# A change to a kernel

A Trainium2 kernel in raw Bass. Each change is traced through the code before it is run; then its result is given, and at the end why.

## The inputs

The reference program's inputs, by name, type and shape:

~~~text
L0_attn_x: float32 [8, 512, 128]
L0_attn_W_in: float32 [128, 1056]
L0_attn_A_log: float32 [32]
L0_attn_dt_bias: float32 [32]
L0_attn_B_norm_bias: float32 [1, 64]
L0_attn_C_norm_bias: float32 [1, 64]
L0_attn_W_out: float32 [256, 128]
L0_ffn_W_r: float32 [128, 128]
L0_ffn_W_k: float32 [128, 128]
L0_ffn_W_v: float32 [128, 128]
L0_ffn_mu_r: float32 [128]
L0_ffn_mu_k: float32 [128]
~~~

## The kernel

This version passes the check below. Parts that the changes do not touch are left out, as marked.

~~~python
from contextlib import ExitStack
import numpy as np
import concourse.bass as bass
from concourse import mybir
F32 = mybir.dt.float32
F32R = mybir.dt.float32r
I32 = mybir.dt.int32
ALU = mybir.AluOpType
ACT = mybir.ActivationFunctionType
AX_X = mybir.AxisListType.X
B, T, D = 8, 512, 128
L = 64
NC_ = T // L
NQ = B // 2
NT = NC_ * NQ
H, P, R, N = 32, 8, 2, 64
DI = H * P
G3 = R + 1
O_BC, O_Z, O_X, O_S = 0, G3 * N, G3 * N + DI, G3 * N + DI + DI * R
NS = 3 * H
WCOLS = O_S + NS
AK = 8
MAX_A = 68.0 / (0.5 * L / 2)
# ... lines 24 to 39 left out
def constants():
    k, m = np.arange(128)[:, None], np.arange(128)[None, :]
    same, kl, ml = k // L == m // L, k % L, m % L
    mid = L // 2 - 1
    mats = {
        "ident": k == m,
        "centring": (k == m) - 1.0 / D,
        "shift": same & (kl == ml + 1),
        "edge": same & (kl == 0) & (ml == L - 1),
        "masks": np.where(m < L, kl < ml, kl == ml),
# ... lines 50 to 54 left out
        "hot": (kl == m) & (m < L),
# ... lines 56 to 59 left out
def build(nc, x, w_in, a_log, dt_bias, bc_bias, w_out, w_r, w_k, w_v, mu, consts, out, force_general=False):
    ctx = ExitStack()
    with ctx:
        def sb(name, *shape, dt=F32):
            return ctx.enter_context(nc.sbuf_tensor(name, list(shape), dt))
# ... lines 65 to 70 left out
        def wait_past(eng, semaphore, value):
            if not isinstance(value, int) or value > 0:
                eng.wait_ge(semaphore, value)
# ... lines 74 to 78 left out
        x_all = sb("x_all", 128, NT, D)
        xnT_all = sb("xnT_all", 128, NT, 128)
        o_all = sb("o_all", 128, NT, D)
        w_sb = sb("w_sb", 128, WCOLS)
        cm = sb("cm", 128, len(CONSTS), 128)
        wo_sb = sb("wo_sb", 128, 2, D)
        wr_sb = sb("wr_sb", 128, D)
        wk_sb = sb("wk_sb", 128, D)
        wv_sb = sb("wv_sb", 128, D)
        mu_sb = sb("mu_sb", 128, 2)
        one_less_mu = sb("one_less_mu", 128, 2)
# ... lines 90 to 114 left out
        one = sb("one", 128, 1)
        def ps(n):
            return ctx.enter_context(nc.psum_tensor(f"bank{n}", [128, 512], F32))
        bank = [ps(n) for n in range(4)]
# ... lines 119 to 122 left out
        yt_ps, o_ps, fk_ps = bank[3][:, 0:DI], bank[3][:, DI:DI + D], bank[3][:, DI + D:DI + D + H]
        p_ps, scores = bank[4][:, 0:DI], pair[:, :, DI:DI + L]
        y_ps, ffn_ps = (bank[6][:, 0:DI], bank[2][:, 0:DI]), bank[7]
        def ffn_bank(name, u):
            late = {5: (7, 7, 0, 1), 6: (5, 2, 0, 7), 7: (4, 5, 6, 3), 8: (4, 5, 6, 2)}
            return bank[late[u]["tkrv".index(name)]] if u in late else ffn_ps
# ... lines 129 to 144 left out
        TURN_BANKS, SCALAR_BANKS, W_BANKS = (0, 1, 4, 5), (2, 3, 7), (6, 0)
# ... lines 146 to 170 left out
        def half(h):
            return slice(64 * h, 64 * h + 64)
# ... lines 173 to 187 left out
        junk_o = sb("junk_o", 128, D)
# ... lines 189 to 192 left out
        x1 = sb("x1", 128, 2, DI * R)
        xg = sb("xg", 128, 2, DI * R)
        bt = sb("bt", 128, 2, 2, 128)
        sg = sb("sg", 128, 2, R, L)
# ... lines 197 to 204 left out
        yk = sb("yk", 128, DI)
        names = ("x_hi x_lo zbc_ps x_ps bc_ready rotated bc_turned rs_now x_silu z_silu sq_done mse_ready rb_ready w_ready "
                 "zec_ready x1_ready xg_ready t_ps t_sb sg_ps sg_ready p_ps p_added st_ready inter_ps y_ps y_ready ysq_done "
                 "yt_ps yt_sb o_ps o_sb st_zero weights").split()
        S = {n: sem(n) for n in names}
        G = {n: sem("g_" + n) for n in ("oh x1k fk_ps fk_sb s1 y_ps yk p_ps st zero own".split())}
        fst = sb("fst", 128, 4 * NQ, 6)
        fag = sb("fag", 128, 4 * NQ, 2)
        fmo = sb("fmo", 128, 4 * NQ)
        frs = sb("frs", 128, 4 * NQ)
# ... lines 215 to 229 stand in the diff
        s_wo = sem("w_out_centred")
        stored = sem("stored")
        fac_v, fac_p = sem("factors_vector"), sem("factors_pool")
        def valid(c):
            return 0 <= c < NC_
        def tiles_in(c):
            return slice(c * NQ, c * NQ + NQ)
        def lo(u):
            return UNITS[u][0]
        def hi(u):
            return UNITS[u][1] if u >= 0 else 0
        def tiles_in(u):
            return slice(lo(u), hi(u))
        def slot(i):
            return i // NQ % 2 * NQ + i % NQ
        def slots(u):
            return slice(slot(lo(u)), slot(hi(u) - 1) + 1)
        def columns(u):
# ... lines 248 to 253 stand in the diff
            return u - 2 if u < NC_ - 1 else NC_ - 3
        def chunk_of(u):
            return lo(u) // NQ
        def column2(i):
            return i // NQ % 2 * 2 * NQ + i % NQ
        def column3(i):
            return column2(i) + NQ
        rounds = []
        for c in range(2, NC_ + 1):
            rounds.append((column2(lo(c - 2)), column2(lo(c - 2)) + (2 * NQ if c >= 4 else NQ), c - 2, c - 4))
        for u2, u3 in ((7, -1), (8, -1), (-1, 5), (-1, 6), (-1, 7), (-1, 8)):
            first, n = (column2(lo(u2)), n_of(u2)) if u2 >= 0 else (column3(lo(u3)), n_of(u3))
# ... lines 266 to 279 left out
        def _(sp_):
            for c in range(NC_):
                for h in range(2):
                    sp_.dma_start(x_all[64 * h:64 * h + 64, NQ * c:NQ * c + NQ, :],
                                  x.rearrange("(q h) (c l) d -> h c l q d", h=2, l=L)[h, c]).then_inc(s_x[c], 16)
            sp_.dma_start(w_sb[:, 0:O_S], w_in[:, 0:O_S]).then_inc(s_wp, 16)
            sp_.dma_start(cm[:, 2:], consts[:, 256:].rearrange("p (n m) -> p n m", m=128)).then_inc(s_c2, 16)
            for dst, src in ((wo_sb[:], w_out.rearrange("(k p) n -> p k n", p=128)), (wr_sb[:], w_r), (wk_sb[:], w_k),
                             (wv_sb[:], w_v), (mu_sb[:], mu), (bcb_sb[:], bc_bias.partition_broadcast(128))):
                sp_.dma_start(dst, src).then_inc(s_w2, 16)
            def rows(h):
                return out.rearrange("(q h) (c l) d -> h c l q d", h=2, l=L)[h]
# ... lines 292 to 296 left out
            for u in range(NC_ - 1, len(UNITS)):
                sp_.wait_ge(C["outv"], hi(u))
                for h in range(2):
                    sp_.dma_start(rows(h)[NC_ - 1][:, lo(u) % NQ:lo(u) % NQ + n_of(u)],
                                  o_all[64 * h:64 * h + 64, tiles_in(u)]).then_inc(stored, 16)
            sp_.wait_ge(stored, 2 * 16 * len(UNITS))
        @block.gpsimd
        def _(pool):
            pool.dma_start(negA[:], a_log.partition_broadcast(128)).then_inc(s_a, 16)
            pool.dma_start(cm[:, 0:2], consts[:, 0:256].rearrange("p (n m) -> p n m", m=128)).then_inc(s_c, 16)
            pool.dma_start(w_sb[:, O_S:], w_in[:, O_S:]).then_inc(s_w, 16)
            pool.dma_start(dtb_sb[:], dt_bias.partition_broadcast(128)).then_inc(s_dtb, 16)
# ... lines 309 to 315 stand in the diff
                nc.gpsimd.tensor_tensor(rs_all[:, k * AK:k * AK + AK], eps_all[:, k * AK:k * AK + AK], halfn[:, 0:AK],
                                        ALU.pow).then_inc(a_rs, 1)
            def lower_part(n, par):
                pool.wait_ge(S["x_hi"], n + 1)
                if not isinstance(n, int) or n >= 2:
                    pool.wait_ge(S["x_ps"], n - 1)
                    pool.wait_ge(S["zbc_ps"], n - 1)
                nc.gpsimd.tensor_tensor(x_lo[:, par], at(xnT_all, n), x_hi[:, par].bitcast(F32),
                                        ALU.subtract).then_inc(S["x_lo"], 1)
            lower_part(0, 0)
            lower_part(1, 1)
            late_t = slice(SPLIT_AT, NT)
# ... lines 328 to 334 left out
            nc.gpsimd.tensor_scalar(wo_mean[:], wo_mean[:], 1.0 / D, None, ALU.mult).then_inc(s_wo, 1)
# ... lines 336 to 339 left out
            def early(n, par):
# ... lines 341 to 343 left out
                nc.gpsimd.tensor_tensor(mse[:], msb[:, par], of_tile(eps_all, n).broadcast_to([128, R]), ALU.add)\
                    .then_inc(S["mse_ready"], 1)
                pool.wait_ge(S["mse_ready"], n + 1)
                nc.gpsimd.tensor_tensor(rb[:, par], mse[:], halfn[:, 0:R], ALU.pow).then_inc(S["rb_ready"], 1)
            def token_factors(n, par):
# ... lines 349 to 353 left out
                nc.gpsimd.tensor_tensor(wx[:, par].rearrange("p a (h r) -> p (a h) r", r=R),
                                        w2_of(n).unsqueeze(2).broadcast_to([128, 2 * H, R]),
                                        rb[:, par].unsqueeze(1).broadcast_to([128, 2 * H, R]),
                                        ALU.mult).then_inc(S["w_ready"], 1)
            def decayed_z(n, q):
                pool.wait_ge(S["z_silu"], n + 1)
                nc.gpsimd.tensor_tensor(zs[:, q].rearrange("p (h e) -> p h e", e=P),
                                        zs[:, q].rearrange("p (h e) -> p h e", e=P),
                                        at(ec_all, n).unsqueeze(2).broadcast_to([128, H, P]),
                                        ALU.mult).then_inc(S["zec_ready"], 1)
            def state(i, q):
                pool.wait_ge(S["p_added"], i + 1)
                pool.wait_ge(S["inter_ps"], i + 1)
                nc.gpsimd.tensor_tensor(st[:, q].rearrange("p (h e) -> p h e", e=P),
                                        sp[:].rearrange("p (h e) -> p h e", e=P),
                                        at(f_all, i).unsqueeze(2).broadcast_to([128, H, P]),
                                        ALU.mult).then_inc(S["st_ready"], 1)
            def factors(u):
                pool.wait_ge(fac_v, FAC_STEPS * (u + 1))
                nc.gpsimd.tensor_tensor(tokc[:, 7, tiles_in(u)], tokc[:, 6, tiles_in(u)], halfn[:, 0:n_of(u)],
                                        ALU.pow).then_inc(fac_p, 1)
            def rstd(k):
                used, n2, n3 = last_use(k)
                pool.wait_ge(C["mom"], k + 1)
                wait_past(pool, C["norm_bias"], used)
                wait_past(pool, C["normed"], n2)
                wait_past(pool, C["res"], n3)
# ... lines 381 to 393 stand in the diff
                for i in range(lo(u), hi(u))[part]:
                    pool.wait_ge(C["res"], i + 1)
                    nc.gpsimd.tensor_scalar(o_all[:, i], o_all[:, i], fnb[:, column3(i):column3(i) + 1], None,
                                            ALU.add).then_inc(C["outv"], 1)
            def ffn(n):
# ... lines 399 to 405 stand in the diff
            def last_ffn():
                rstd(6)
                carry(6)
                factors(7)
                rstd(7)
                factors(8)
                carry(7)
                rstd(8)
                pool_outputs(4, slice(0, 4))
# ... lines 415 to 441 left out
        def _(act):
            act.wait_ge(s_a, 16)
            nc.scalar.activation(negA[:], negA[:], ACT.Exp).then_inc(s2, 1)
            def copy_in(n, par):
# ... lines 446 to 451 left out
                nc.scalar.activation(x_hi[:, par], at(xnT_all, n), ACT.Copy).then_inc(S["x_hi"], 1)
            def evacuate(n):
                act.wait_ge(a_tr, n + 1)
                nc.scalar.activation(xnT_all[:, 4 * n:4 * n + 4], bank[TURN_BANKS[n % 4]][:], ACT.Copy).then_inc(a_ev, 1)
            def tanh_lam(k):
                act.wait_ge(a_scaled, 2 * (k + 1))
                t = slice(k * AK, k * AK + AK)
                nc.scalar.activation(b_all[:, t], s_all[:, t, H:2 * H], ACT.Tanh, scale=0.5).then_inc(a_tanh, 1)
# ... lines 460 to 464 left out
            nc.scalar.activation(w_s[:], bank[6][:, 0:NS], ACT.Copy).then_inc(s_ws, 1)
# ... lines 466 to 470 left out
            for j in range(2):
                act.wait_ge(s_wc, j + 1)
                nc.scalar.activation(w_hi[:, 480 * j:480 * j + 480], bank[W_BANKS[j]][:, 0:480], ACT.Copy).then_inc(s_whi, 1)
# ... lines 474 to 484 left out
            for j in range(2):
                act.wait_ge(p_cum, 1 + j)
                nc.scalar.activation(ec_all[:, 16 * j:16 * j + 16].rearrange("p t h -> p (t h)"), bank[CUM_BANKS[j]][:],
                                     ACT.Exp, scale=flag[:, 0:1]).then_inc(s2, 1)
                nc.scalar.activation(eg_all[:, 16 * j:16 * j + 16].rearrange("p t h -> p (t h)"), bank[CUM_BANKS[j]][:],
                                     ACT.Exp, scale=flag[:, 1:2]).then_inc(s2, 1)
# ... lines 491 to 497 left out
            def cos_sin(j, t, slots=range(4)):
                act.wait_ge(t_turn[j], TURN_STEPS)
                for slot in slots:
                    src, scale, bias = ((turns, -1.0, halfpi[:, 0:1]), (ang_in, -1.0, 0.0), (ang_in, 1.0, 0.0),
                                        (turns, -1.0, halfpi[:, 0:1]))[slot]
                    nc.scalar.activation(cs_all[:, t, slot * H:slot * H + H], src[:, t], ACT.Sin, scale=scale,
                                         bias=bias).then_inc(s2, 1)
            cos_sin(0, slice(0, NQ))
            def squares(n, par):
# ... lines 507 to 511 left out
                for r in range(R):
                    cols = slice(2 * r * N, (2 * r + 1) * N)
                    nc.scalar.activation(junk[:, cols], bank[0][:, cols], ACT.Square,
                                         scale=float(N) ** -0.5, accum_out=msb[:, par, r:r + 1])
                nc.scalar.activation(junk[:, N:2 * N], bank[0][:, N:2 * N], ACT.Square, scale=float(N) ** -0.5,
                                     accum_out=at(csq_all, n)).then_inc(S["sq_done"], 1)
            def rstd_of(n, par):
                nc.scalar.activation(rsn[:, par:par + 1], of_tile(rs_all, n), ACT.Copy).then_inc(S["rs_now"], 1)
            def x_gate(n, par):
                act.wait_ge(S["rs_now"], n + 1)
                act.wait_ge(S["x_ps"], n + 1)
                nc.scalar.activation(x_ps[:], x_ps[:], ACT.Silu, scale=rsn[:, par:par + 1]).then_inc(S["x_silu"], 1)
            def z_gate(n, q):
# ... lines 525 to 527 left out
                nc.scalar.activation(zs[:, q], bank[0][:, O_Z:O_Z + DI], ACT.Silu, scale=rsn[:, q % 2:q % 2 + 1])\
                    .then_inc(S["z_silu"], 1)
            def turned(n, par):
                act.wait_ge(S["t_ps"], n + 1)
                nc.scalar.activation(bt[:, par].rearrange("p g m -> p (g m)"), t_ps, ACT.Copy).then_inc(S["t_sb"], 1)
            def late_yt(i):
                act.wait_ge(S["yt_ps"], i + 1)
                act.wait_ge(S["o_ps"], i)
                nc.scalar.activation(yt[:].rearrange("p k m -> p (k m)"), yt_ps, ACT.Copy).then_inc(S["yt_sb"], 1)
            def late_ysq(i, par):
                act.wait_ge(S["ysq_done"], i)
                act.wait_ge(S["y_ready"], i + 1)
                nc.scalar.activation(junk_y[:], y[:, par], ACT.Square, scale=float(DI) ** -0.5,
                                     accum_out=at(ysq_all, i)).then_inc(S["ysq_done"], 1)
            def late_o(i):
                act.wait_ge(S["o_ps"], i + 1)
                nc.scalar.activation(at(o_all, i), o_ps, ACT.Copy)
                act.wait_ge(S["o_sb"], i)
                nc.scalar.activation(junk_o[:], o_ps, ACT.Square, scale=float(D) ** -0.5,
                                     accum_out=at(osq_all, i)).then_inc(S["o_sb"], 1)
            def empty_ffn_bank(n):
                c, q = divmod(n, NQ)
                if q == 0 and valid(c - 3):
                    k_relu(c - 3)
                if q == 1 and valid(c - 3):
                    gate_r(c - 3)
                if q == 3 and valid(c - 2):
# ... lines 555 to 572 left out
            def normed(u, part=slice(0, NQ)):
                act.wait_ge(C["norm_bias"], round2(u) + 1)
                wait_past(act, C["tr_ps"], ahead(u) + 1)
                for i in range(lo(u), hi(u))[part]:
                    k = column2(i)
                    nc.scalar.activation(xn2[:, slot(i)], x_all[:, i], ACT.Identity, scale=frs[:, k:k + 1],
                                         bias=fnb[:, k:k + 1]).then_inc(C["normed"], 1)
            def gate_r(u):
                act.wait_ge(C["r_ps"], u + 1)
                wait_past(act, C["f"], hi(ahead(u)))
                nc.scalar.activation(th[:, slots(u)].rearrange("p q d -> p (q d)"), ffn_bank("r", u)[:, 0:n_of(u) * D],
                                     ACT.Tanh, scale=0.5).then_inc(C["th"], 1)
# ... lines 585 to 595 stand in the diff
                nc.scalar.activation(ka[:, columns(u)], ffn_bank("k", u)[:, 0:n_of(u) * 128], ACT.Relu)\
                    .then_inc(C["k_relu"], 1)
            def k_square(u):
                act.wait_ge(C["k_relu"], u + 1)
                nc.scalar.activation(ka[:, columns(u)], ka[:, columns(u)], ACT.Square).then_inc(C["k_act"], 1)
            def outputs(u):
                act.wait_ge(C["norm_bias"], round3(u) + 1)
                act.wait_ge(C["outv"], lo(u))
                for i in range(lo(u), hi(u)):
                    act.wait_ge(C["res"], i + 1)
                    nc.scalar.activation(o_all[:, i], o_all[:, i], ACT.Identity,
                                         bias=fnb[:, column3(i):column3(i) + 1]).then_inc(C["outv"], 1)
            def last_ffn():
                late_o(NT - 2)
                normed(6, slice(0, 2))
                late_yt(NT - 1)
                late_ysq(NT - 1, 1)
                normed(6, slice(2, 4))
                late_o(NT - 1)
                k_relu(5)
# ... lines 616 to 618 left out
                normed(7)
                k_relu(6)
                k_square(6)
                turned_x(7)
                normed(8)
                gate_r(6)
                k_relu(7)
# ... lines 626 to 628 left out
                k_relu(8)
# ... lines 630 to 635 left out
            def ffn(n):
                c, q = divmod(n, NQ)
                if q == 0 and valid(c - 3):
                    k_square(c - 3)
                if q == 1 and valid(c - 2):
                    normed(c - 2)
                if q == 2 and valid(c - 4):
                    outputs(c - 4)
            act.wait_ge(S["st_zero"], 2)
            for n in range(-2, NT):
                step(n, n % NQ)
                ffn(n)
                if n < 0:
                    cos_sin(0, slice(NQ, NT // 2), range(2 * n + 4, 2 * n + 6))
                elif 0 < n < NQ:
                    cos_sin(1, slice(NT // 2, NT), ((0, 1), (2,), (3,))[n - 1])
            last_ffn()
        @block.tensor
        def _(pe):
# ... lines 655 to 657 left out
            def turn_x(n):
                pe.wait_ge(s_x[n], 32)
                wait_past(pe, a_ev, n - 3)
                for t in range(4 * n, 4 * n + 4):
                    mm = nc.tensor.transpose(bank[TURN_BANKS[n % 4]][:, (t % 4) * 128:(t % 4) * 128 + 128], x_all[:, t],
                                             c_("ident"))
                mm.then_inc(a_tr, 1)
            def project_scalars(n):
                pe.wait_ge(a_ev, n + 1)
                wait_past(pe, a_scaled, n - 2)
                for t in range(4 * n, 4 * n + 4):
                    mm = nc.tensor.matmul(bank[SCALAR_BANKS[n % 3]][:, (t % 4) * NS:(t % 4) * NS + NS], xnT_all[:, t], w_s[:],
                                          start=True, stop=True)
                mm.then_inc(a_mm, 1)
# ... lines 672 to 685 left out
            def project_bc(n, par):
# ... lines 687 to 689 left out
                for k, (a, b) in enumerate(parts):
                    mm = nc.tensor.matmul(zbc_ps[:, 0:O_X], a[:, par], b[:, 0:O_X], start=(k == 0), stop=(k == 2))
                mm.then_inc(S["zbc_ps"], 1)
            def project_x(n, par):
# ... lines 694 to 696 left out
                for k, (a, b) in enumerate(parts):
                    mm = nc.tensor.matmul(x_ps[:], a[:, par], b[:, O_X:O_S], start=(k == 0), stop=(k == 2))
                mm.then_inc(S["x_ps"], 1)
# ... lines 700 to 743 left out
            def turn(n, q):
# ... lines 745 to 747 left out
                for k in range(2):
                    mm = nc.tensor.transpose(t_ps[:, 128 * k:128 * k + 128],
                                             turned_bc[:, q, k:k + 2].rearrange("p g n -> p (g n)"), c_("ident"))
                mm.then_inc(S["t_ps"], 1)
            def score(n, par, general):
                pe.wait_ge(S["t_sb"], n + 1)
                pe.wait_ge(S["sg_ready"], n)
                if general:
                    wait_past(pe, G["st"], n * L)
                else:
                    wait_past(pe, S["p_ps"], min(n, NT - NQ))
                for crossed in (1, 0):
                    for r in range(R):
                        h = (r + crossed) % 2
                        mm = nc.tensor.matmul(scores[half(h), r], bt[half(r), par, r, half(h)],
                                              bt[half(r), par, 1 - r, half(h)], start=True, stop=True)
                mm.then_inc(S["sg_ps"], 1)
            def rx(buf, r):
                return buf.rearrange("p (h r e) -> p r h e", r=R, e=P)[:, r]
            def new_state(r, q, x):
                for h in range(2):
                    mm = nc.tensor.matmul(p_ps[half(1 - h)], turned_bc[half(h), q, 2 * r], rx(x, r)[half(h)],
                                          start=(r == 0), stop=(r == R - 1))
                return mm
            def from_state(par, state, stop):
                for h in range(2):
                    mm = nc.tensor.matmul(y_ps[par][half(h)], bt[half(1 - h), par, h, half(h)], state[half(1 - h)],
                                          start=True, stop=stop)
                return mm
            def within_chunk(par, a, r, x, start, stop):
                for h in range(2):
                    mm = nc.tensor.matmul(y_ps[par][half(h)], sg[half(h), a, r], rx(x, r)[half(h)], start=start,
                                          stop=stop)
                return mm
            def state_part(n):
                if n >= NQ:
                    pe.wait_ge(S["st_ready"], n - NQ + 1)
                else:
                    pe.wait_ge(S["st_zero"], 2)
# ... lines 787 to 790 left out
            def mix(n, q, par):
                def earlier_tokens(r):
                    within_chunk(par, 0, r, x1[:, par], start=False, stop=False)
                def own_token(r):
                    return within_chunk(par, 1, r, xg[:, par], start=False, stop=(r == R - 1))
                def next_state(r):
                    if carries(n):
                        mm = new_state(r, q, x1[:, par])
                        if r == R - 1:
                            mm.then_inc(S["p_ps"], 1)
                pe.wait_ge(S["inter_ps"], n + 1)
                pe.wait_ge(S["x1_ready"], n + 1)
                pe.wait_ge(S["y_ready"], n)
                pe.wait_ge(S["sg_ready"], n + 1)
                pe.wait_ge(S["p_added"], min(n, NT - NQ))
                earlier_tokens(0)
                next_state(0)
                earlier_tokens(1)
                next_state(1)
                pe.wait_ge(S["xg_ready"], n + 1)
                own_token(0)
                if n + 1 < NT:
                    state_part(n + 1)
                own_token(1).then_inc(S["y_ps"], 1)
            def mix_general(i, q, par):
                def gate():
                    nc.tensor.matmul(scores[:, 1, 0:1], c_("ident"), one[:], start=True, stop=True)
                def token(t):
                    n = i * L + t
# ... lines 820 to 831 left out
                    for r in range(R):
                        mm = new_state(r, q, xk[:])
                    mm.then_inc(G["p_ps"], 1)
# ... lines 835 to 839 left out
                wait_past(pe, G["st"], i * L)
# ... lines 841 to 843 left out
                steps(pe, L, token, first=1 if i == 0 else 0)
                pe.wait_ge(G["yk"], (i + 1) * L)
                for r in range(R):
                    mm = within_chunk(par, 1, r, xg[:, par], start=(r == 0), stop=(r == R - 1))
                mm.then_inc(S["y_ps"], 1)
            def y_turn(i, par):
                pe.wait_ge(S["y_ready"], i + 1)
                pe.wait_ge(S["o_sb"], i)
                for k in range(2):
                    mm = nc.tensor.transpose(yt_ps[:, k * 128:k * 128 + 128], y[:, par, k * 128:k * 128 + 128],
                                             c_("ident"))
                mm.then_inc(S["yt_ps"], 1)
            def y_out(i):
                pe.wait_ge(S["yt_sb"], i + 1)
                if i == 0:
                    pe.wait_ge(s_wo, 4)
# ... lines 860 to 867 stand in the diff
                    pe.wait_ge(S["weights"], 4)
                elif u < 6:
                    pe.wait_ge(C["f"], hi(u - 1))
# ... lines 871 to 903 stand in the diff
                    pe.wait_ge(S["bc_ready"], NT)
                    pe.wait_ge(S["z_silu"], NT)
                elif u == 6:
                    pe.wait_ge(C["th"], 6)
                elif u == 7:
                    pe.wait_ge(S["y_ready"], NT)
                else:
# ... lines 911 to 921 stand in the diff
                    pe.wait_ge(S["xg_ready"], NT)
                elif u == 6:
                    pe.wait_ge(C["k_relu"], 6)
                elif u == 7:
                    pe.wait_ge(S["o_sb"], NT)
                else:
                    pe.wait_ge(C["k_relu"], 7)
                for k, i in enumerate(range(lo(u), hi(u))):
                    mm = nc.tensor.matmul(ffn_bank("v", u)[:, k * D:k * D + D], ka[:, slot(i) * 128:slot(i) * 128 + 128],
# ... lines 931 to 939 stand in the diff
                project_k(6, general)
                project_v(5)
                turn_normed(7)
                project_r(6)
                project_v(6)
                project_k(7, general)
                turn_normed(8)
                project_r(7)
                project_v(7)
                project_k(8, general)
                project_r(8)
                project_v(8)
            def ffn(n, general):
                c, q = divmod(n, NQ)
                if q == 0 and valid(c - 3):
                    project_r(c - 3)
                if q == 1 and valid(c - 3):
                    project_v(c - 3)
                if q == 2 and valid(c - 2):
                    turn_normed(c - 2)
                if q == 3 and valid(c - 2):
                    project_k(c - 2, general)
            def step(n, general):
# ... lines 963 to 971 left out
                if within(n):
                    (mix_general if general else mix)(n, q, par)
                elif not general:
# ... lines 975 to 995 left out
        def _(dve):
            vec = nc.vector
            def first_stats(k):
# ... lines 999 to 1005 left out
                vec.tensor_tensor(mo[:, 1], st8[:, :, 2], st8[:, :, 5], ALU.add).then_inc(a_mo, 1)
# ... lines 1007 to 1009 left out
                vec.scalar_tensor_tensor(out=mo[:, 3], in0=mo[:, 2], scalar=float(D // 4), in1=mo[:, 1], op0=ALU.mult,
                                         op1=ALU.add).then_inc(a_mo, 1)
                dve.wait_ge(a_mo, base + 4)
                vec.tensor_scalar(eps_all[:, k * AK:k * AK + AK], mo[:, 3], 1.0 / D, float(EPS_LN), ALU.mult, ALU.add)\
                    .then_inc(a_mo, 1)
            def scaled(k):
                dve.wait_ge(a_rs, k + 1)
                for n in (2 * k, 2 * k + 1):
                    t = slice(4 * n, 4 * n + 4)
                    dve.wait_ge(a_mm, n + 1)
                    vec.tensor_tensor(s_all[:, t], bank[SCALAR_BANKS[n % 3]][:, 0:4 * NS].rearrange("p (t s) -> p t s", t=4),
                                      rs_all[:, t].unsqueeze(2).broadcast_to([128, 4, NS]), ALU.mult).then_inc(a_scaled, 1)
                t = slice(k * AK, k * AK + AK)
                dve.wait_ge(a_scaled, 2 * k + 2)
                vec.tensor_tensor(dt_all[:, t], s_all[:, t, 0:H], dtb_sb[:].unsqueeze(1).broadcast_to([128, AK, H]),
                                  ALU.add).then_inc(a_dt, 1)
# ... lines 1026 to 1041 left out
            for j in range(2):
                dve.wait_ge(s_whi, j + 1)
                cols = slice(480 * j, 480 * j + 480)
                vec.tensor_tensor(w_lo[:, cols], bank[W_BANKS[j]][:, 0:480], w_hi[:, cols].bitcast(F32), ALU.subtract)\
                    .then_inc(s_split, 1)
            tiles_of = lambda j: slice(16 * j, 16 * j + 16)
            vec.memset(pre3[:, 0:NQ], 0.0).then_inc(t_pre, 1)
            for j in range(2):
                dve.wait_ge(a_exp, 2 * j + 2)
                dt = dt_all[:, tiles_of(j)]
                vec.tensor_scalar(dt, dt, 1e9, 1.0, ALU.min, ALU.add).then_inc(t_min, 1)
            dve.wait_ge(a_tanh, NT // AK)
            vec.tensor_scalar(b_all[:], b_all[:], 0.5, 0.5, ALU.mult, ALU.add).then_inc(t_sig, 1)
            dve.wait_ge(a_rs, NT // AK)
            vec.tensor_scalar(eps_all[:], eps_all[:], EPS_RMS, None, ALU.mult).then_inc(s_eps, 1)
            def step_sizes(j):
# ... lines 1058 to 1061 left out
                vec.tensor_tensor(la_all[:, tiles_of(j)], dt, negA[:].unsqueeze(1).broadcast_to([128, 16, H]),
                                  ALU.mult).then_inc(t_la, 1)
            def thetas(j):
                t = tiles_of(j)
                vec.tensor_reduce(mdt[:, t], dt_all[:, t], AX_X, ALU.add).then_inc(t_mdt, 1)
                dve.wait_ge(t_mdt, 1 + j)
                vec.scalar_tensor_tensor(out=th_all[:, t], in0=s_all[:, t, 2 * H:], scalar=1.0 / H,
                                         in1=mdt[:, t].unsqueeze(2).broadcast_to([128, NT // 2, H]), op0=ALU.mult,
                                         op1=ALU.mult).then_inc(t_th, 1)
                dve.wait_ge(t_th, 1 + j)
                for c in range(max(1, NC_ // 2 * j), NC_ // 2 * (1 + j)):
                    dve.wait_ge(t_pre, c)
                    vec.tensor_tensor(pre3[:, NQ * c:NQ * c + NQ], pre3[:, NQ * c - NQ:NQ * c],
                                      th_all[:, NQ * c - NQ:NQ * c], ALU.add).then_inc(t_pre, 1)
            def first_factors():
                t = slice(0, SPLIT_AT)
# ... lines 1078 to 1081 left out
            def whole_turns(j):
# ... lines 1083 to 1085 left out
                vec.tensor_scalar(tf, bank[ANGLE_BANKS[j]][:], float(1 / (2 * np.pi)), MAGIC, ALU.mult, ALU.add).then_inc(t_turn[j], 1)
# ... lines 1087 to 1089 left out
                vec.scalar_tensor_tensor(out=af, in0=tf, scalar=-TWO_PI_HI, in1=bank[ANGLE_BANKS[j]][:], op0=ALU.mult,
                                         op1=ALU.add).then_inc(t_turn[j], 1)
            def sine_cosine_angles(j):
                tf, af = flat(turns)[:, cols_of(j)], flat(ang)[:, cols_of(j)]
                dve.wait_ge(t_turn[j], 3)
                vec.scalar_tensor_tensor(out=af, in0=tf, scalar=-TWO_PI_LO, in1=af, op0=ALU.mult, op1=ALU.add)\
# ... lines 1096 to 1100 left out
            cols_of = lambda j: slice(512 * j, 512 * j + 512)
# ... lines 1102 to 1109 left out
            vec.tensor_reduce(wo_mean[:], wo_sb[:], AX_X, ALU.add).then_inc(s_wo, 1)
            def token_weights(j):
                t = tiles_of(j)
                dve.wait_ge(s2, S_CUM[j])
                dve.wait_ge(p_next, 1 + j)
                vec.tensor_tensor(w2_all[:, t, 0], bank[NEXT_BANKS[j]][:].rearrange("p (t h) -> p t h", h=H), eg_all[:, t],
                                  ALU.mult).then_inc(S["weights"], 1)
                if j == 1:
                    dve.wait_ge(t_g[1], 1)
                vec.tensor_tensor(w2_all[:, t, 1], g_all[:, t], eg_all[:, t], ALU.mult).then_inc(S["weights"], 1)
# ... lines 1120 to 1131 stand in the diff
            def rotations(n, q):
                dve.wait_ge(S["bc_ready"], n + 1)
                vec.tensor_tensor(rot[:], bc[:].rearrange("p (g a n) -> p g a n", g=G3, a=2).unsqueeze(3)
                                  .broadcast_to([128, G3, 2, 2, H]),
                                  at(cs_all, n).rearrange("p (a j n) -> p a j n", a=2, j=2).unsqueeze(1)
                                  .broadcast_to([128, G3, 2, 2, H]), ALU.mult).then_inc(S["rotated"], 1)
                dve.wait_ge(S["rotated"], n + 1)
                vec.tensor_tensor(turned_bc[:, q].rearrange("p g (j n) -> p g j n", j=2), rot[:, :, 0], rot[:, :, 1],
                                  ALU.add).then_inc(S["bc_turned"], 1)
            def weighted_x(n, par, a):
# ... lines 1142 to 1144 left out
                vec.tensor_tensor((x1, xg)[a][:, par].rearrange("p (a e) -> p a e", e=P),
                                  x_ps[:].rearrange("p (a e) -> p a e", e=P),
                                  wx[:, par, a].unsqueeze(2).broadcast_to([128, H * R, P]),
                                  ALU.mult).then_inc(S[("x1_ready", "xg_ready")[a]], 1)
            def mask(n):
                dve.wait_ge(S["sg_ps"], n + 1)
                vec.tensor_tensor(sg[:], scores.unsqueeze(1).broadcast_to([128, 2, R, L]),
                                  c_("masks").rearrange("p (a m) -> p a m", a=2).unsqueeze(2)
                                  .broadcast_to([128, 2, R, L]), ALU.mult).then_inc(S["sg_ready"], 1)
            def state(i, q):
# ... lines 1155 to 1157 left out
                vec.tensor_tensor(sp[:], p_ps, st[:, q], ALU.add).then_inc(S["p_added"], 1)
            def gated_y(n, q, par, general):
# ... lines 1160 to 1164 left out
                if general:
                    vec.tensor_tensor(yk[:], y_ps[par], yk[:], ALU.add).then_inc(G["own"], 1)
                    dve.wait_ge(G["own"], n + 1)
                vec.tensor_tensor(y[:, par], yk[:] if general else y_ps[par], zs[:, q], ALU.mult).then_inc(S["y_ready"], 1)
            def tokens_general(i, q, par):
# ... lines 1170 to 1172 left out
                def token(t):
                    n = i * L + t
                    hot = cm[:, CONSTS.index("hot"), bass.ds(t, 1) if not isinstance(t, int) else slice(t, t + 1)]
# ... lines 1176 to 1178 left out
                    vec.tensor_scalar(xk[:], x1[:, par], hot, None, ALU.mult).then_inc(G["x1k"], 1)
# ... lines 1180 to 1184 left out
                    vec.tensor_tensor(sk[:].rearrange("p (h e) -> p h e", e=P), st[:, q].rearrange("p (h e) -> p h e", e=P),
                                      fk[:].unsqueeze(2).broadcast_to([128, H, P]), ALU.mult).then_inc(G["s1"], 1)
# ... lines 1187 to 1189 left out
                    vec.scalar_tensor_tensor(out=yk[:], in0=y_ps[par], scalar=hot, in1=yk[:], op0=ALU.mult,
                                             op1=ALU.add).then_inc(G["yk"], 1)
                    dve.wait_ge(G["p_ps"], n + 1)
                    dve.wait_ge(G["s1"], n + 1)
                    vec.tensor_tensor(st[:, q], p_ps, sk[:], ALU.add).then_inc(G["st"], 1)
                steps(dve, L, token, first=1 if isinstance(i, int) and i == 0 else 0)
                dve.wait_ge(G["yk"], (i + 1) * L)
            def factor_terms(u):
# ... lines 1198 to 1200 left out
                vec.scalar_tensor_tensor(out=tokc[:, 1, t], in0=ysq_all[:, t, 0], scalar=EPS_LN, in1=osq_all[:, t, 0],
                                         op0=ALU.mult, op1=ALU.add).then_inc(fac_v, 1)
                vec.tensor_tensor(tokc[:, 2, t], csq_all[:, t, 0], eps_all[:, t], ALU.add).then_inc(fac_v, 1)
                dve.wait_ge(fac_v, FAC_STEPS * u + 2)
                vec.scalar_tensor_tensor(out=tokc[:, 6, t], in0=tokc[:, 2, t], scalar=EPS_LN * EPS_RMS * SCALE2_INV,
                                         in1=tokc[:, 1, t], op0=ALU.mult, op1=ALU.add).then_inc(fac_v, 1)
            def residual(u):
                dve.wait_ge(fac_p, u + 1)
                for i in range(lo(u), hi(u)):
                    vec.scalar_tensor_tensor(out=x_all[:, i], in0=o_all[:, i], scalar=tokc[:, 7, i:i + 1],
                                             in1=x_all[:, i], op0=ALU.mult, op1=ALU.add).then_inc(C["x1"], 1)
            def stats2(u):
                for i in range(lo(u), hi(u)):
                    dve.wait_ge(C["x1"], i + 1)
                    vec.bn_stats(fst[:, column2(i)], x_all[:, i]).then_inc(C["stats"], 1)
            def moments(k):
                used, n2, n3 = last_use(k)
                wait_past(dve, C["norm_bias"], used)
                wait_past(dve, C["pow"], used)
                wait_past(dve, C["stats"], hi(rounds[k][2]))
                wait_past(dve, C["stats3"], hi(rounds[k][3]))
                t = slice(rounds[k][0], rounds[k][1])
                for j in range(t.start, t.stop):
                    vec.bn_aggr(fag[:, j], fst[:, j]).then_inc(C["agg"], 1)
                dve.wait_ge(C["agg"], aggregated(k))
                vec.tensor_scalar(fmo[:, t], fag[:, t, 1], EPS_LN, None, ALU.add).then_inc(C["mom"], 1)
            def norm_biases(k):
                used, n2, n3 = last_use(k)
                dve.wait_ge(C["pow"], k + 1)
                wait_past(dve, C["normed"], n2)
                wait_past(dve, C["outv"], n3)
# ... lines 1232 to 1237 stand in the diff
                wait_past(dve, C["res"], hi(ahead(u)))
                for k, i in enumerate(range(lo(u), hi(u))):
                    vec.scalar_tensor_tensor(out=ff[:, slot(i)], in0=th[:, slot(i)], scalar=1.0,
                                             in1=ffn_bank("v", u)[:, k * D:k * D + D],
                                             op0=ALU.add, op1=ALU.mult).then_inc(C["f"], 1)
            def stats3(u):
                for i in range(lo(u), hi(u)):
                    dve.wait_ge(C["f"], i + 1)
                    vec.bn_stats(fst[:, column3(i)], ff[:, slot(i)]).then_inc(C["stats3"], 1)
            def last_residual(u):
                dve.wait_ge(C["pow"], round3(u) + 1)
                dve.wait_ge(C["x1"], hi(u))
                for i in range(lo(u), hi(u)):
                    vec.scalar_tensor_tensor(out=o_all[:, i], in0=ff[:, slot(i)], scalar=frs[:, column3(i):column3(i) + 1],
                                             in1=x_all[:, i], op0=ALU.mult, op1=ALU.add).then_inc(C["res"], 1)
            def ffn(n):
                c, q = divmod(n, NQ)
                if q == 0 and valid(c - 2):
                    moments(c - 2)
                if q == 1 and valid(c - 2):
                    norm_biases(c - 2)
                if q == 1 and valid(c - 4):
                    last_residual(c - 4)
                if q == 2 and valid(c - 1):
                    factor_terms(c - 1)
                if q == 2 and valid(c - 3):
# ... lines 1264 to 1268 left out
            def last_ffn(general):
                stats2(6)
                moments(6)
                factor_terms(7)
                if general:
                    tokens_general(NT - 1, NQ - 1, 1)
                gated_y(NT - 1, NQ - 1, 1, general)
                norm_biases(6)
                residual(7)
                stats2(7)
                moments(7)
# ... lines 1280 to 1285 stand in the diff
                gated_v(5)
# ... lines 1287 to 1294 stand in the diff
                gated_v(7)
                stats3(7)
                moments(11)
                gated_v(8)
                stats3(8)
                moments(12)
                norm_biases(10)
                last_residual(6)
                norm_biases(11)
                last_residual(7)
                norm_biases(12)
                last_residual(8)
            def step(n, q, general):
# ... lines 1308 to 1311 left out
                    if not general and carries(n - 1):
                        state(n - 1, (q - 1) % NQ)
                if within(n):
                    mask(n)
                ffn(n)
                if within(n + 1):
                    weighted_x(n + 1, (q + 1) % 2, 0)
                if within(n + 2) and not (isinstance(n, int) and n == -2):
                    biased(n + 2)
                if within(n + 1):
# ... lines 1322 to 1327 stand in the diff
                dve.wait_ge(s2, CS_FIRST)
                step(-2, NQ - 2, general)
                whole_turns(1)
                step(-1, NQ - 1, general)
                token_weights(1)
                step(0, 0, general)
                sine_cosine_angles(1)
                step(1, 1, general)
                dve.wait_ge(s2, CS_HALF)
                step(2, 2, general)
# ... lines 1338 to 1345 left out
            dve.wait_ge(S["st_zero"], 2)
# ... lines 1347 to 1351 left out
def kernel(L0_attn_x, L0_attn_W_in, L0_attn_A_log, L0_attn_dt_bias, L0_attn_B_norm_bias, L0_attn_C_norm_bias,
# ... lines 1353 to 1374 left out
    out = nc.dram_tensor("out", (B, T, D), F32, kind="ExternalOutput").ap()
# ... lines 1376 to 1378 left out
~~~

## The check

Each version is built for the chip and then run in the instruction-level simulator with its race detector on. The run must end, and the outputs must be finite and agree with the reference within bounds. A version can fail by a data race, a semaphore race, a deadlock, NaN or inf, wrong values, a read of memory that it has not written, or a refusal by the build. The simulator fills memory that was never written with NaN and refuses most reads of bytes that still belong to an earlier tile.

## Change 1, to the kernel above

~~~diff
--- before.py
+++ after.py
@@ -215,15 +215,13 @@
         fnb = sb("fnb", 128, 4 * NQ)
         wo_mean = sb("wo_mean", 128, 2)
         xn2 = flat(dt_all).rearrange("p (q d) -> p q d", d=D)
-        curT = sb("curT", 128, 2 * B, L)
-        prevT = sb("prevT", 128, 2 * B, L)
-        w_cur = sb("w_cur", 128, 2, D)
-        w_prev = sb("w_prev", 128, 2, D)
+        mixed = [sb(f"mixed_{n}", 128, 2 * B, L) for n in "kr"]
+        shifted = sb("shifted", 128, 2 * B, L + 1)
         ka = sb("ka", 128, 2 * B * L)
         th = sb("th", 128, 2 * NQ, D)
         wv_half = sb("wv_half", 128, D)
         ff = sb("ff", 128, 2 * NQ, D)
-        cnames = ("x1 stats agg mom pow norm_bias normed tr_ps tr_sb carried shifted k_ps k_relu k_act r_ps th "
+        cnames = ("x1 stats agg mom pow norm_bias normed tr_ps tr_sb carried mixed k_ps k_relu k_act r_ps th "
                   "v_ps f stats3 res outv").split()
         C = {n: sem("c_" + n) for n in cnames}
         s_mix = sem("mixing_weights")
@@ -248,6 +246,10 @@
             return slice(slots(u).start * 128, slots(u).stop * 128)
         def sequences(u):
             return slice(2 * slots(u).start, 2 * slots(u).stop)
+        def within_chunk_of(m, u):
+            return slice(m * B + 2 * (lo(u) % NQ), m * B + 2 * (lo(u) % NQ + n_of(u)))
+        def turned_ps(u):
+            return ffn_bank("t", u)[:, 0:n_of(u) * 128].rearrange("p (b l) -> p b l", l=L)
         def n_of(u):
             return hi(u) - lo(u)
         def ahead(u):
@@ -309,7 +311,7 @@
             nc.gpsimd.memset(halfn[:], -0.5).then_inc(s_ones, 1)
             nc.gpsimd.memset(one[:], 1.0).then_inc(s_ones, 1)
             nc.gpsimd.memset(st[:], 0.0).then_inc(S["st_zero"], 1)
-            nc.gpsimd.memset(curT[:], 0.0).then_inc(S["st_zero"], 1)
+            nc.gpsimd.memset(shifted[:], 0.0).then_inc(S["st_zero"], 1)
             pool.wait_ge(s_ones, 2)
             for k in range(NT // AK):
                 pool.wait_ge(a_mo, (k + 1) * FIRST_MOM)
@@ -381,13 +383,9 @@
                 t = slice(rounds[k][0], rounds[k][1])
                 nc.gpsimd.tensor_tensor(frs[:, t], fmo[:, t], halfn[:, 0:t.stop - t.start], ALU.pow).then_inc(C["pow"], 1)
             def carry(c):
-                if c == 0:
-                    pool.wait_ge(S["st_zero"], 2)
-                pool.wait_ge(C["tr_sb"], c)
-                wait_past(pool, C["r_ps"], c - 1)
-                to, of = c % 2 * B, (c + 1) % 2 * B
-                nc.gpsimd.tensor_tensor(prevT[:, to:to + B, 0:1], curT[:, of:of + B, L - 1:L],
-                                        one[:].unsqueeze(1).broadcast_to([128, B, 1]), ALU.mult).then_inc(C["carried"], 1)
+                pool.wait_ge(C["mixed"], 2 * c)
+                nc.gpsimd.tensor_tensor(shifted[:, :, 0:1], shifted[:, :, L:L + 1],
+                                        one[:].unsqueeze(1).broadcast_to([128, 2 * B, 1]), ALU.mult).then_inc(C["carried"], 1)
             def pool_outputs(u, part):
                 pool.wait_ge(C["norm_bias"], round3(u) + 1)
                 pool.wait_ge(C["outv"], lo(u) + part.start)
@@ -399,7 +397,7 @@
                 c, q = divmod(n, NQ)
                 if q == 0 and valid(c - 2):
                     rstd(c - 2)
-                if q == 1 and valid(c - 2):
+                if q == 1 and valid(c - 2) and c > 2:
                     carry(c - 2)
                 if q == 2 and valid(c - 1):
                     factors(c - 1)
@@ -585,11 +583,11 @@
             def turned_x(u):
                 act.wait_ge(C["tr_ps"], u + 1)
                 wait_past(act, C["carried"], chunk_of(u))
-                wait_past(act, C["r_ps"], ahead(u) + 1)
-                b = sequences(u)
-                x_t = ffn_bank("t", u)[:, 0:n_of(u) * 128].rearrange("p (b l) -> p b l", l=L)
-                nc.scalar.activation(curT[:, b], x_t, ACT.Copy).then_inc(C["tr_sb"], 1)
-                nc.scalar.activation(prevT[:, b, 1:], x_t[:, :, 0:L - 1], ACT.Copy).then_inc(C["shifted"], 1)
+                if u == 0:
+                    act.wait_ge(s_mix, 1)
+                for m in range(2):
+                    nc.scalar.activation(shifted[:, within_chunk_of(m, u), 1:], turned_ps(u), ACT.Identity,
+                                         scale=one_less_mu[:, 1 - m:2 - m]).then_inc(C["tr_sb"], 1)
             def k_relu(u):
                 act.wait_ge(C["k_ps"], u + 1)
                 wait_past(act, C["v_ps"], ahead(u) + 1)
@@ -860,8 +858,7 @@
                 for k in range(2):
                     mm = nc.tensor.matmul(o_ps, yt[:, k], wo_sb[:, k], start=(k == 0), stop=(k == 1))
                 mm.then_inc(S["o_ps"], 1)
-            cur = curT[:].rearrange("p b l -> p (b l)")
-            prev = prevT[:].rearrange("p b l -> p (b l)")
+            mixed_k, mixed_r = (m[:].rearrange("p b l -> p (b l)") for m in mixed)
             def turn_normed(u):
                 pe.wait_ge(C["normed"], hi(u))
                 if u == 0:
@@ -871,33 +868,23 @@
                 elif u < 8:
                     pe.wait_ge(S["sg_ready"], NT)
                 else:
-                    pe.wait_ge(C["shifted"], 8)
+                    pe.wait_ge(C["mixed"], 16)
                 for k, i in enumerate(range(lo(u), hi(u))):
                     mm = nc.tensor.transpose(ffn_bank("t", u)[:, k * 128:k * 128 + 128], xn2[:, slot(i)], c_("ident"))
                 mm.then_inc(C["tr_ps"], 1)
-            def project_k(u, general, part=(0, 1)):
-                pe.wait_ge(C["tr_sb"], u + 1)
-                if u == 0:
-                    pe.wait_ge(s_mix, 6)
-                elif u == 6:
+            def project_k(u, general):
+                pe.wait_ge(C["mixed"], 2 * u + (2 if u < 6 else 1))
+                if u == 6:
                     pe.wait_ge(S["t_sb"], NT)
                     pe.wait_ge(S["y_ready"], NT)
                 elif u == 7:
-                    pe.wait_ge(C["shifted"], 7)
+                    pe.wait_ge(C["mixed"], 14)
                 elif u == 8:
                     pe.wait_ge(C["k_relu"], 8)
-                k_ps = ffn_bank("k", u)[:, 0:n_of(u) * 128]
-                if 0 in part:
-                    pe.wait_ge(C["shifted"], u + 1)
-                    nc.tensor.matmul(k_ps, w_cur[:, 0], cur[:, columns(u)], start=True, stop=False)
-                if 1 in part:
-                    pe.wait_ge(C["carried"], chunk_of(u) + 1)
-                    nc.tensor.matmul(k_ps, w_prev[:, 0], prev[:, columns(u)], start=False, stop=True)\
-                        .then_inc(C["k_ps"], 1)
+                nc.tensor.matmul(ffn_bank("k", u)[:, 0:n_of(u) * 128], wk_sb[:], mixed_k[:, columns(u)], start=True,
+                                 stop=True).then_inc(C["k_ps"], 1)
             def project_r(u):
-                pe.wait_ge(C["tr_sb"], u + 1)
-                pe.wait_ge(C["shifted"], u + 1)
-                pe.wait_ge(C["carried"], chunk_of(u) + 1)
+                pe.wait_ge(C["mixed"], 2 * u + 2)
                 if u < 5:
                     pe.wait_ge(C["k_relu"], u + 1)
                 elif u == 5:
@@ -911,11 +898,12 @@
                     pe.wait_ge(C["th"], 8)
                 for k, i in enumerate(range(lo(u), hi(u))):
                     r_ps, at_i = ffn_bank("r", u)[:, k * D:k * D + D], slice(slot(i) * 128, slot(i) * 128 + 128)
-                    nc.tensor.matmul(r_ps, cur[:, at_i], w_cur[:, 1], start=True, stop=False)
-                    mm = nc.tensor.matmul(r_ps, prev[:, at_i], w_prev[:, 1], start=False, stop=True)
+                    mm = nc.tensor.matmul(r_ps, mixed_r[:, at_i], wr_sb[:], start=True, stop=True)
                 mm.then_inc(C["r_ps"], 1)
             def project_v(u):
                 pe.wait_ge(C["k_act"], u + 1)
+                if u == 0:
+                    pe.wait_ge(s_mix, 2)
                 if u < 5:
                     pe.wait_ge(C["th"], u + 1)
                 elif u == 5:
@@ -931,9 +919,8 @@
                                           wv_half[:], start=True, stop=True)
                 mm.then_inc(C["v_ps"], 1)
             def last_ffn(general):
-                project_k(5, general, (0,))
                 y_turn(NT - 1, 1)
-                project_k(5, general, (1,))
+                project_k(5, general)
                 y_out(NT - 1)
                 turn_normed(6)
                 project_r(5)
@@ -1120,12 +1107,7 @@
             def mixing_weights():
                 dve.wait_ge(s_w2, 16 * 6)
                 vec.tensor_scalar(one_less_mu[:], mu_sb[:], -1.0, 1.0, ALU.mult, ALU.add).then_inc(s_mix, 1)
-                for n, (w_, m) in enumerate(((wk_sb, 1), (wr_sb, 0))):
-                    vec.tensor_scalar(w_cur[:, n], w_[:], mu_sb[:, m:m + 1], None, ALU.mult).then_inc(s_mix, 1)
                 vec.tensor_scalar(wv_half[:], wv_sb[:], 0.5, None, ALU.mult).then_inc(s_mix, 1)
-                dve.wait_ge(s_mix, 1)
-                for n, (w_, m) in enumerate(((wk_sb, 1), (wr_sb, 0))):
-                    vec.tensor_scalar(w_prev[:, n], w_[:], one_less_mu[:, m:m + 1], None, ALU.mult).then_inc(s_mix, 1)
             def biased(n):
                 dve.wait_ge(S["zbc_ps"], n + 1)
                 vec.tensor_tensor(bc[:], zbc_ps[:, 0:G3 * N], bcb_sb[:], ALU.mult).then_inc(S["bc_ready"], 1)
@@ -1232,6 +1214,13 @@
                 t = slice(rounds[k][0], rounds[k][1])
                 vec.scalar_tensor_tensor(out=fnb[:, t], in0=fag[:, t, 0], scalar=-1.0, in1=frs[:, t], op0=ALU.mult,
                                          op1=ALU.mult).then_inc(C["norm_bias"], 1)
+            def mix(u):
+                for m, used in enumerate(("k_ps", "r_ps")):
+                    dve.wait_ge(C["tr_sb"], 2 * u + 1 + m)
+                    wait_past(dve, C[used], ahead(u) + 1)
+                    vec.scalar_tensor_tensor(out=mixed[m][:, sequences(u)], in0=turned_ps(u), scalar=mu_sb[:, 1 - m:2 - m],
+                                             in1=shifted[:, within_chunk_of(m, u), 0:L], op0=ALU.mult,
+                                             op1=ALU.add).then_inc(C["mixed"], 1)
             def gated_v(u):
                 dve.wait_ge(C["th"], u + 1)
                 dve.wait_ge(C["v_ps"], u + 1)
@@ -1280,6 +1269,7 @@
                 last_residual(4)
                 factor_terms(8)
                 norm_biases(7)
+                mix(6)
                 residual(8)
                 stats2(8)
                 moments(8)
@@ -1287,8 +1277,10 @@
                 norm_biases(8)
                 stats3(5)
                 moments(9)
+                mix(7)
                 gated_v(6)
                 norm_biases(9)
+                mix(8)
                 last_residual(5)
                 stats3(6)
                 moments(10)
@@ -1322,6 +1314,8 @@
                     weighted_x(n + 1, (q + 1) % 2, 1)
                 if within(n + 2):
                     rotations(n + 2, (q + 2) % NQ)
+                if q == NQ - 1 and valid(n // NQ - 2):
+                    mix(n // NQ - 2)
             biased(0)
             def tiles(general):
                 token_weights(0)
~~~

### Trace

1. Hunks in order.
 - Buffers: `curT`, `prevT`, `w_cur`, `w_prev` go; `mixed` (two of [128,16,64]) and `shifted` [128,16,65] arrive; semaphore `shifted` becomes `mixed`.
 - Helpers `within_chunk_of` and `turned_ps` are new.
 - Pool: the memset moves to `shifted`; `carry` copies column L to column 0 and starts at c=1.
 - Scalar `turned_x`: two scaled copies, two `tr_sb` increments per unit.
 - PE: `turn_normed(8)`, `project_k`, `project_r` wait on `mixed`; `project_v(0)` waits `s_mix` 2; matmuls use `wk_sb` and `wr_sb` directly.
 - `last_ffn` on PE: the split of `project_k(5)` goes.
 - Vector: `mixing_weights` shrinks to two increments; `mix(u)` is new, called at q == 3 and three times in `last_ffn`.

2. Space and operands. Old buffers: 4096+4096+1024+1024 = 10240 bytes per partition. New: 8192+4160 = 12352. Growth is 2112 bytes; the full total cannot be formed. The `scalar_tensor_tensor` has one PSUM tensor input (`turned_ps`), one SBUF input, an SBUF output and a [128,1] pointer scalar; the Trainium skill's PSUM page allows one PSUM tensor input on VectorE. Carry is SBUF only on the Pool. All legal.

3. Is the arithmetic the same? m=0 is k: `mu_sb[:, 1:2]`, formerly `(wk_sb, 1)`. m=1 is r: column 0, formerly `(wr_sb, 0)`. `shifted[..., 1:]` holds (1-mu)·x and `0:L` is read, so token l gets x of l-1. Row scaling on the contraction dim commutes with the weight product. Shapes for u=8: `lo % NQ` = 2, two tiles, so rows 4:8 (m=0) or 12:16 (m=1) of `shifted`, and `sequences` 12:16 of `mixed`, each [128,4,64]. The values match.

4. Who writes column 0? Before chunk 0 the memset of `shifted` gives the second `st_zero`; Scalar waits `S["st_zero"], 2` before its loop, Vector waits the same before the tiles. For chunk c, `carry(c)` waits `mixed >= 2*c`: c=1 waits 2, c=5 waits 10, c=7 waits 14 (units 0..6). It then copies L to 0. `turned_x(u)` waits `carried >= chunk_of(u)`: carries now count from c=1, so chunk 1 waits 1 and units 7 and 8 both wait 7. Thus overwriting columns 1..L comes after the copy, and the copy after both mixes read. `mix(u)` reaches column 0 through `tr_sb`, which came after `carried`. No hole there.

5. Weights. `act.wait_ge(s_mix, 1)` in `turned_x(0)` covers `one_less_mu`; `pe.wait_ge(s_mix, 2)` covers `wv_half`. PE reads `wk_sb` and `wr_sb` behind `mixed`, whose engine earlier passed `dve.wait_ge(s_w2, 16 * 6)`. Both increments of `s_mix` come from one in-order engine, so value 1 means the first.

6. Reuse of `mixed`. `wait_past(dve, C[used], ahead(u) + 1)`: u=2 waits `k_ps` 1, then `r_ps` 1; u=8 has ahead 5 and waits 6. PE reads of the same columns are done before the overwrite.

7. Is the transposed bank still being read when PE rewrites it? For u<5 all four roles are bank 7; `project_k` waits `2*u+2`, both mixes. u=5: t and k on 7, waits 12. u=6: k on bank 2, t on bank 5, waits 13; the second mix still reads bank 5, a different bank. u=7: k on bank 5, waits 15, above the 14 that frees it. `turn_normed(8)` rewrites bank 4 behind `mixed` 16. u=8: k on bank 5 behind `k_relu` 8. PE writes are all covered.

8. Do Scalar and Vector read one bank together? `dve.wait_ge(C["tr_sb"], 2 * u + 1 + m)` lets mix m=0 start once the first Scalar copy ends, while Scalar's m=1 copy may still read the same bank. The PSUM page says two engines on one bank × quadrant collide, reads included, so on silicon this is a hazard. For the check it is a read beside a read: neither alters bytes. Whether the detector flags it is unsettled by the lines. One hint: `project_r(5)` on bank 0 waits both `bc_ready` NT and `z_silu` NT, which would suit Vector and Scalar reading that bank independently, but the waits in `squares` and `z_gate` are left out, and redundant waits exist elsewhere (`t_sb` beside `y_ready`). This stays an open risk.

9. Deadlock in the steady part. At n=11, PE's `turn_normed(0)` was issued at n=10; Scalar's `turned_x` call lies among left-out lines. Vector's `mix(0)` is last in step 11, after `mask`, `weighted_x`, `rotations` of that step, so Scalar's and PE's needs from the step are issued before it. `turn_normed(u)` waits `f` of u-1; the `gated_v` call is in left-out lines. At n=31, `mix(5)` precedes `tokens_general` in `last_ffn` and needs only `turned_x(5)` and counts 4 of `k_ps` and `r_ps`. No cycle shows.

10. Deadlock in the tail. `mix(6)` needs `carried` 6 (Pool: `rstd(6)`, then `carry(6)` on `mixed` 12) and `turn_normed(6)` after `norm_biases(6)`, issued earlier on Vector. `carry(7)` follows `rstd(7)` and `factors(8)`; `moments(7)` and `factor_terms(8)` precede `mix(6)`. `norm_biases(8)` waits `pow` 9 from `rstd(8)`, behind `carry(7)` on `mixed` 14, already met. `mix(7)` follows `norm_biases(8)`; its `turned_x(7)` needs `normed(7)` and `k_relu(6)`, both fed by `mixed` 13. `gated_v(6)` needs `gate_r(6)`, after `normed(8)` and `project_r(6)` at 14. `mix(8)` needs `turned_x(8)`, in left-out lines; `turn_normed(8)` at 16 is met by `mix(7)`. The printed order holds.

11. Removed waits. `project_k` lost `tr_sb`, `shifted`, `carried`: `mixed` implies all three. `project_k(0)` lost `s_mix` 6, a count no longer reached and no longer asked in printed lines. `turned_x` lost `r_ps` of ahead: its buffer is now guarded by `carried`, and `mixed` by step 6.

12. Weighing. Bytes, counts and order close. The riskiest new access is the shared Scalar/Vector read of the transposed bank; no line orders it, and the forecast rests on read beside read not being counted as a conflict by the check. PE's rewrite of that bank is closed by `pe.wait_ge(C["mixed"], 2 * u + (2 if u < 6 else 1))`. A pass is the likelier outcome, a bank conflict the main alternative.

Verdict before the run: it passes the check (chance of passing: 68 in 100).

### Result

The version failed with a data race.

~~~text
PsumBankConflict: PSUM bank conflict (core 0): DVE READ(bank7) and the earlier Activation READ(bank7) both use PSUM bank 7, partitions 0-31, and nothing orders them: the earlier instruction is Activation instruction #195 and engine DVE is only synchronized with Activation instructions through #194.
Prior Instruction I-1708 : ACT Activation out=[dt.float32@shifted_set+521:[[1040, 128], [65, 8], [1, 64]]] in=[dt.float32@bank7_set:[[512, 128], [1, 512]], 0, dt.float32@one_less_mu_set:[[2, 128], [1, 1]], 0] func=ActivationFunctionType.Identity  update:S[c_tr_sb]++1
Current Instruction I-7482 : DVE TensorScalarPtr wait:S[c_tr_sb]>=1 out=[dt.float32@mixed_k_set:[[1024, 128], [1, 512]]] in=[dt.float32@bank7_set:[[512, 128], [1, 512]], dt.float32@mu_sb_set+1:[[2, 128], [1, 1]], dt.float32@shifted_set:[[1040, 128], [65, 8], [1, 64]]] op0=AluOpType.mult reverse0=False op1=AluOpType.add reverse1=False apply_transpose=False is_tensor_scalar_addr=False is_scalar_tensor_tensor=True is_tensor_tensor_scan=False negate_second_output=False  update:S[c_mixed]++1
~~~

## Trying a fix

Step 8 found it. Activation #195 is the m=1 copy of `turned_x(0)` (`shifted`+521 is row 8, column 1). `mix(0)` with m=0 waits only `c_tr_sb>=1`, which covers Activation through #194, so both engines may read bank 7 together.

~~~diff
--- before.py
+++ after.py
@@ -1216,6 +1216,6 @@
                                          op1=ALU.mult).then_inc(C["norm_bias"], 1)
             def mix(u):
+                dve.wait_ge(C["tr_sb"], 2 * u + 2)
                 for m, used in enumerate(("k_ps", "r_ps")):
-                    dve.wait_ge(C["tr_sb"], 2 * u + 1 + m)
                     wait_past(dve, C[used], ahead(u) + 1)
                     vec.scalar_tensor_tensor(out=mixed[m][:, sequences(u)], in0=turned_ps(u), scalar=mu_sb[:, 1 - m:2 - m],
~~~

Waiting for `2 * u + 2` places both Scalar reads of the transposed bank before either Vector read, for every unit. Both copies are issued together in `turned_x(u)`, with no wait between them and none on `mix(u)`, so no cycle arises. Later Scalar reads of that bank come behind PE waits on `mixed`. No space is added. What remains is a fault hidden by the first one, perhaps in the tail or the left-out lines. Chance of passing: 87 in 100.

The patched version passed the check.

The run confirms the cure under the check; the patched version was not run on a chip. The one count holds the first Vector read behind both Scalar reads. It gives up only the overlap of mix m=0 with the m=1 copy, which is the fault itself, so no order beyond need is added. Both mixed inputs and the carry stay as the change set them out. No other printed place needs the same mend.

## Why change 1 failed

Two engines on one PSUM bank × quadrant collide, reads against reads included: the Trainium skill's PSUM page states it, and the check applies it. Before the change only Scalar read the transposed values in PSUM in the printed lines, with both copies in `turned_x`, so its own queue kept them apart. On silicon the fault shows only if the reads overlap in time: the page then gives `PSUM_COLLISION`, status 1004, and mostly wrong data for the readers.

The trace in hindsight. Step 8 cited the rule that reads collide, then set the hazard aside with "neither alters bytes", and step 12 rested the forecast on that. The assumption was that the check counts only accesses that change data. The PSUM page says "reads against reads included", and the check lists a data race as a failure without exempting reads. That rule, with `2*0 + 1 + 0` = 1 of two increments, was enough to show the hazard; that the detector counts two reads was settled by the message.

Step 8's hint about `project_r(5)` decided nothing. Step 10 said that `normed(7)` and `k_relu(6)` are both fed by `mixed` 13; only `k_relu(6)` is, through `project_k(6)`, while `normed(7)` waits on `norm_bias` and `tr_ps`. This slip did not affect the result.

Step 7 cleared PE's rewrites of the bank, and the printed counts bear that out; it did not cover Scalar against Vector.

To carry over. When a change makes a second engine read a PSUM bank that ScalarE already reads, check that the wait covers the last ScalarE read of that bank, not just the one whose result is consumed: two reads by different engines on one bank and quadrant collide.
